# A change to a kernel

A Trainium2 kernel in raw Bass. Each change is traced through the code before it is run; then its result is given, and at the end why.

## The inputs

From the reference program:

~~~python
kernel_name = 'mk_pixart_seq_d2_seqx_r4_8d52cf'
~~~

The reference program's inputs, by name, type and shape:

~~~text
x: float32 [2, 1024, 256]
ctx_1024: float32 [2, 154, 256]
cond_1024: float32 [2, 256]
L0_xcond_Wq: float32 [256, 256]
L0_xcond_bq: float32 [256]
L0_xcond_Wkv: float32 [256, 512]
L0_xcond_bkv: float32 [512]
L0_xcond_Wp: float32 [256, 256]
L0_xcond_bp: float32 [256]
L0_xcond_Wss_q: float32 [256, 512]
L0_xcond_bss_q: float32 [512]
L0_xcond_Wss_kv: float32 [256, 512]
L0_xcond_bss_kv: float32 [512]
L1_xcond_ln_gamma: float32 [256]
L1_xcond_ln_beta: float32 [256]
L1_xcond_Wq: float32 [256, 256]
L1_xcond_Wk: float32 [256, 256]
L1_xcond_Wv: float32 [256, 256]
L1_xcond_router_W: float32 [768, 3]
L1_xcond_router_b: float32 [3]
L1_xcond_e_w1: float32 [3, 768, 512]
L1_xcond_e_b1: float32 [3, 512]
L1_xcond_e_w2: float32 [3, 512, 256]
L1_xcond_e_b2: float32 [3, 256]
L1_xcond_gate_w1: float32 [768, 256]
L1_xcond_gate_b1: float32 [256]
L1_xcond_gate_w2: float32 [256, 256]
L1_xcond_gate_b2: float32 [256]
L1_xcond_out_w: float32 [256, 256]
L1_xcond_out_b: float32 [256]
~~~

## The kernel

This version passes the check below. Parts that the changes do not touch are left out, as marked.

~~~python
from contextlib import ExitStack
import numpy as np
import concourse.bass as bass
from concourse import mybir
F32 = mybir.dt.float32
F32R = mybir.dt.float32r
I32 = mybir.dt.int32
ALU = mybir.AluOpType
ACT = mybir.ActivationFunctionType
AXX = mybir.AxisListType.X
P = 128
B, LQ, D = 2, 1024, 256
LK = 154
NH, DH = 16, 16
KC = D // P
CT = 512
NC = B * LQ // CT
CPB = NC // B
TJ = CT // P
GH = 4
NG = NH // GH
NU = NG + 1
GR = NC * NG
KP = 160
KT = LK - P
E, RH = 3, 512
HB = E * RH // P
GB = D // P
M1 = HB + GB
W1N = M1 * P
SC1 = LK + E
EPS = 1e-5
TAIL3 = 96
PAIR = ((slice(0, 64), slice(64, 128)), (slice(64, 128), slice(0, 64)))
# ... lines 35 to 41 stand in the diff
    _at += _w
SMW = _at
SHAPES = {
# ... lines 45 to 52 left out
def build(nc, dram, out):
    ctx = ExitStack()
    with ctx:
        def sem(name):
            return ctx.enter_context(nc.semaphore(name))
        def sb(name, shape, dt=F32, where=ctx):
            return where.enter_context(nc.sbuf_tensor(name, list(shape), dt))
        pair = ctx.enter_context(nc.psum_tensor("pair", [P, 2, 512], F32))
        bank = [ctx.enter_context(nc.psum_tensor(f"bank{i}", [P, 512], F32)) for i in range(6)]
# ... lines 62 to 74 stand in the diff
        ctxt = sb("ctx_sb", (P, 3, D), F32, pre0)
# ... lines 76 to 81 stand in the diff
        raw.close()
        w2l = sb("w2l", (P, HB, D), F32R)
        b2 = sb("b2", (P, E, D))
        ab1 = sb("ab1", (P, M1, B))
        kq = sb("kq", (P, KC, B, SC1))
        vf = sb("vf", (P, KC, B, KP))
        vt = sb("vt", (P, KC, B, 32))
        mr = sb("mr", (P, B, E, LK))
        cr = sb("cr", (P, B, E))
# ... lines 91 to 95 left out
        def sm(name, i=0, n=1):
            return small[:, SM[name][0] + i:SM[name][0] + i + n]
        ops = ExitStack()
        ctxT = sb("ctxT_sb", (P, KC, B, KP), F32, ops)
        pw = sb("pw", (P, 3, KC, D), F32, ops)
        pk = sb("pk", (P, KC, B, KP), F32, ops)
        outb = sb("outb_sb", (P, D), F32, ops)
# ... lines 103 to 111 left out
        sb("place", (P, KC, W1N))
        l0 = ExitStack()
        KRW, KKW = GH * LK, GH * P
        keys_ = sb("keys", (P, B, NG, KRW + KKW + 2 * P), F32R, l0)
        kr, kk = keys_[:, :, :, 0:KRW], keys_[:, :, :, KRW:KRW + KKW]
        kt = keys_[:, :, :, KRW + KKW:KRW + KKW + 2 * P].rearrange("p b g (s n) -> p b g s n", s=2)
        bp = sb("bp_sb", (P, D), F32, l0)
        wp = sb("wp_sb", (P, KC, D), F32, l0)
        wqh = sb("wqh", (P, KC, NG, P), F32R, l0)
        wql = sb("wql", (P, KC, NG, P), F32R, l0)
        ssc = sb("ssc", (P, 8, B), F32, l0)
        vmain = sb("vmain", (P, B, NH, 32), F32, l0)
        vtail = sb("vtail", (P, B, NG, P), F32, l0)
# ... lines 125 to 130 left out
        warm = sb("warm", (P, 1), F32, l0)
        csilu = sb("csilu", (P, KC, B), F32, l0)
# ... lines 133 to 150 stand in the diff
        mh, ml, mt = m_[:, :, 0, :], m_[:, :, 1, :], m_[0:TAIL3, :, 2, :]
        gw2 = sb("gw2_sb", (P, KC, D), F32, l1)
# ... lines 153 to 177 left out
        l1.close()
# ... lines 179 to 194 stand in the diff
        pj_d, qh_r, ql_r = sem("proj_done"), sem("qh_ready"), sem("ql_ready")
        s1_d, mx_d, nm_d = sem("rowscores_done"), sem("max_done"), sem("shift_added")
        st_d, ex_d, av_d, u_r = sem("keyscores_done"), sem("exp_done"), sem("av_done"), sem("u_ready")
        uz_d, z_r, zt_d, zt_r = sem("uz_done"), sem("z_ready"), sem("zt_done"), sem("zt_ready")
        wp_d, xb_r, x1_r = sem("wp_done"), sem("xb_ready"), sem("x1_ready")
        m_mm, mt_r, m_h, m_l = sem("m_mm"), sem("tail_keys_copied"), sem("m_hi"), sem("m_lo")
        l_r, l_t, nf_r, nh_r, nl_r = sem("l_ready"), sem("l_taken"), sem("nxf_ready"), sem("nxh_ready"), sem("nxl_ready")
        sc_d, nm1_r, e1_d, pn_r, w_t = sem("sc_done"), sem("nmx_ready"), sem("e1_done"), sem("pn_ready"), sem("w_taken")
        wh_r, w_r, lg_r, le_r, pr_r = sem("wh_ready"), sem("w_ready"), sem("lg_ready"), sem("le_ready"), sem("pr_ready")
        h_mm, h_r, g_mm, gz_r, th_r = sem("h_mm"), sem("h_ready"), sem("g_mm"), sem("gz_ready"), sem("th_ready")
        w2_r, hh_r, hl_r = sem("w2_split"), sem("hidden_hi"), sem("hidden_lo")
        y_mm, y_r, f_r, o_r = sem("y_mm"), sem("y_used"), sem("delta_ready"), sem("out_ready")
# ... lines 207 to 228 stand in the diff
                fill = [()] * 6
                first = list(front1(0))
                if c > 0 and gi < 2:
                    fill = [(s,) for t in (0, 1) for s in tile_steps(TJ * (c - 1) + 2 * gi + t)]
# ... lines 233 to 248 left out
                for i in () if c and gi < 2 else (2, 5) if gi == 2 else (0, 2, 4, 5) if c == 0 or gi == 3 and prep < len(PREP) - 6 else (0, 2, 5):
                    if i == (5 if gi == 2 else 2) and c >= CPB:
                        fill[i] += (("m", 2 * (c - CPB) + gi - 2), ("m_taken", 2 * (c - CPB) + gi - 2))
# ... lines 252 to 257 stand in the diff
                order += [fill[5]]
# ... lines 259 to 307 left out
        def l1_steps():
# ... lines 309 to 335 left out
            yield from products(NC - 1, HB - 1)
# ... lines 337 to 342 stand in the diff
            return [B_F[0][:, :], B_F[1][:, :]] if c else B_S
# ... lines 344 to 346 left out
        def walk(steps, parts):
            for s in steps:
                if s[0] in parts:
                    parts[s[0]](*s[1:])
        block = ctx.enter_context(nc.Block())
        @block.sync
        def _(sp):
# ... lines 354 to 366 stand in the diff
                if n == 1:
                    sp.wait_ge(prep_r, len(OPS))
# ... lines 369 to 385 left out
        def _(pool):
            count = [0]
            def link(ins):
                count[0] += 1
# ... lines 390 to 414 stand in the diff
                for j in (2 * half, 2 * half + 1):
                    n = TJ * c + j
                    pool.wait_ge(ln_r, n + 1)
                    g_.tensor_tensor(x[:, n, :], x[:, n, :], bp[:], ALU.add).then_inc(xb_r, 1)
# ... lines 419 to 432 left out
            def piece(i):
                o = slice(256 * i, 256 * i + 256)
                pool.wait_ge(ld_b[i], 16)
                g_.tensor_copy(w1h[:, :, o], stage[1][:]).then_inc(w1_r, 1)
                pool.wait_ge(w1_r, 2 * i + 1)
                g_.tensor_tensor(w1l[:, :, o], stage[1][:], w1h[:, :, o], ALU.subtract).then_inc(w1_r, 1)
                if i + 1 < NW1:
# ... lines 440 to 447 stand in the diff
            pool.wait_ge(m_h, m_hi(MTAIL))
# ... lines 449 to 454 left out
            def final(n):
                pool.wait_ge(f_r, n + 1)
                g_.tensor_tensor(x[:, n, :], x[:, n, :], acc[:, n % TJ, :], ALU.add).then_inc(o_r, 1)
            walk(l1_steps(), {"hsplit": hsplit, "final": final, "ln_stats": lambda c: newton(NC + c)})
        @block.scalar
        def _(act):
            def load(dst, name):
# ... lines 462 to 486 stand in the diff
                if c:
                    act.wait_ge(xl_r, 2 * (c - 1) + half + 1)
                o = 2 * P * half
# ... lines 490 to 515 stand in the diff
                act.wait_ge(pj_d, g + 1)
                if g == 0:
                    act.wait_ge(xq_0, 2)
                if g >= 2:
                    act.wait_ge(st_d, (GH + 1) * (g - 1))
                for s_, (r, low) in enumerate(PAIR):
                    A(xq[r, g % 2, s_, :], B_P[g % 2][r, :], ACT.Identity,
                      bias=small[r, SM["bq"][0] + g % NG:SM["bq"][0] + g % NG + 1]).then_inc(qh_r, 1)
            def keys(g, k):
                n = (GH + 1) * g + k
                act.wait_ge(st_d, n + 1)
# ... lines 527 to 540 stand in the diff
            def ztr(n):
# ... lines 542 to 581 left out
            def hidden(c, m):
# ... lines 583 to 588 left out
                else:
# ... lines 590 to 592 left out
                    dst = hid[:, q % 2, :]
                A(dst, B_H[n % 2][:, :], ACT.Silu, bias=ab1[:, m, c // CPB:c // CPB + 1]).then_inc(h_r, 1)
            def gate(n):
                act.wait_ge(gz_r, n + 1)
                if n >= TJ:
# ... lines 598 to 604 stand in the diff
        def _(dve):
            V = nc.vector
            count = [0]
            def link(ins):
                count[0] += 1
                ins.then_inc(dch, 1)
                dve.wait_ge(dch, count[0])
            def stats(tiles):
# ... lines 613 to 643 left out
            def xsplit(c, half):
                o = slice(2 * P * half, 2 * P * half + 2 * P)
                dve.wait_ge(xf_r, KC * (2 * c + half + 1))
                if c:
                    dve.wait_ge(pj_d, NG * c)
# ... lines 649 to 654 stand in the diff
            rsqrt(TJ, 3)
# ... lines 656 to 658 left out
            def adaln(half):
                dve.wait_ge(ss_mm, 2 - half)
                for i in (4 * half, 4 * half + 2):
                    ins = V.scalar_tensor_tensor(ssc[:, i:i + 2, :], SS_BANK[half][:, B * i:B * (i + 2)].rearrange("p (m b) -> p m b", b=B),
                                                 1.0 if i % 4 == 0 else 0.0, sm("bss", i, 2).unsqueeze(2).broadcast_to([P, 2, B]),
# ... lines 664 to 728 stand in the diff
                stats([(j, x[:, TJ * c + j, :]) for j in (2 * half, 2 * half + 1)])
            def chunk_rsqrt(c):
                guess().then_inc(rg_r, 1)
            def rows(g, q):
# ... lines 733 to 747 left out
            def uz(n):
# ... lines 749 to 753 left out
                V.tensor_tensor(z[:, n % 2, :].rearrange("p (h d) -> p h d", h=NH), heads[:, :, 0:DH],
                                rz[:].unsqueeze(2).broadcast_to([P, NH, DH]), ALU.mult).then_inc(z_r, 1)
            def wproj(n):
                dve.wait_ge(wp_d, n + 1)
                dve.wait_ge(xb_r, n + 1)
# ... lines 759 to 766 stand in the diff
                elif t[0] == "anchor_t":
                    m0 = 4 * t[1]
                    w = min(4, M1 - m0)
                    ins = V.tensor_tensor(ab1[:, m0:m0 + w, :], src[:, 0:32 * w].rearrange("p (m c) -> p m c", m=w)[:, :, 0:B],
                                          sm("b1", m0, w).unsqueeze(2).broadcast_to([P, w, B]), ALU.add)
# ... lines 772 to 786 stand in the diff
                    w = 2 - t[1]
                    dve.wait_ge(ld["outb"], 16)
                    ins = V.tensor_tensor(b2[:, 2 * t[1]:2 * t[1] + w, :], src[:, 0:w * D].rearrange("p (e n) -> p e n", e=w),
                                          outb[:].unsqueeze(1).broadcast_to([P, w, D]), ALU.add)
                else:
                    ins = V.tensor_tensor(cr[:], src[:, 0:B * E].rearrange("p (b e) -> p b e", b=B),
                                          sm("rb", 0, E).unsqueeze(1).broadcast_to([P, B, E]), ALU.add)
                ins.then_inc(prep_r, 1)
# ... lines 795 to 903 left out
            def final(n):
                c, j = divmod(n, TJ)
                dve.wait_ge(y_r, TJ * (E * c + E - 1) + j + 1)
                dve.wait_ge(th_r, n + 1)
                V.scalar_tensor_tensor(acc[:, j, :], th[:, j, :], 1.0, acc[:, j, :], ALU.add, ALU.mult).then_inc(f_r, 1)
# ... lines 909 to 915 stand in the diff
        @block.tensor
        def _(pe):
            mm = nc.tensor.matmul
            def same(column):
                return column.broadcast_to([P, P])
            def passes(dst, terms, first=True, last=True, free=False):
                for i, (a, b_) in enumerate(terms):
                    ins = mm(dst, a, b_, start=first and i == 0, stop=last and i == len(terms) - 1,
                             skip_group_check=free)
                return ins
# ... lines 926 to 935 stand in the diff
                w = P if t < 2 else 64
# ... lines 937 to 944 left out
            def xt(c, half):
                bank_ = ln_bank(c, half)
                if (c, half) != (0, 1):
                    take_tok(xf_r, KC * (2 * c + half + 1))
                for j in (2 * half, 2 * half + 1):
                    pe.wait_ge(ln_r, TJ * c + j + 1)
                    for k in range(KC):
                        ins = nc.tensor.transpose(bank_[:, 2 * P * k + P * (j % 2):2 * P * k + P * (j % 2) + P],
                                                  lnt[:, j, P * k:P * k + P], ident[:])
# ... lines 954 to 986 stand in the diff
                terms = [(wqh[:, k, gi, :], xh[:, k, :]), (wqh[:, k, gi, :], xl[:, k, :]), (wql[:, k, gi, :], xh[:, k, :])]
# ... lines 988 to 990 left out
            def rows(g, q):
# ... lines 992 to 999 stand in the diff
                    pe.wait_ge(mx_d, n)
# ... lines 1001 to 1004 left out
            def shift(g):
# ... lines 1006 to 1011 left out
            def keys(g, k):
# ... lines 1013 to 1038 stand in the diff
                for j in range(GH):
                    pe.wait_ge(ex_d, (GH + 1) * g + j + 1)
# ... lines 1041 to 1072 left out
            def prep(n):
# ... lines 1074 to 1088 left out
                elif t[0] == "w2":
                    pe.wait_ge(ld_a[4 + t[1]], 16)
                    pe.wait_ge(ld["outw"], 16)
# ... lines 1092 to 1097 stand in the diff
                    pe.wait_ge(ld["pwk" if t[0] == "pk" else "pwv"], 16)
                    ins = passes(bk_[:, 0:B * KP], [(w[:, k, P * t[1]:P * t[1] + P], ctxT[:, k].rearrange("p b n -> p (b n)"))
# ... lines 1100 to 1190 left out
            def part(c, m):
# ... lines 1192 to 1196 left out
                for j in range(TJ):
                    if r == 0 and q and j % 2 == 0:
                        pe.wait_ge(y_r, TJ * (E * c + e - 1) + j + 2)
                    hi, lo = hs[:, q % 3, 0, P * j:P * j + P], hs[:, q % 3, 1, P * j:P * j + P]
                    ins = passes(y_tile(j), [(hi, w2h[:, m, :]), (lo, w2h[:, m, :]), (hi, w2l[:, m, :])],
                                 first=r == 0 and j % 2 == 0, last=r == 3, free=True)
                ins.then_inc(y_mm, 1)
            rows_parts = {"uz": uz, "zt": ztr, "wp": wproj, "m": mpiece}
            front_parts = {"nxt": nxt, "score": score, "wtr": wtr}
            walk(l0_steps(), {"xt": xt, "val": val, "proj": proj, "rows": rows, "shift": shift, "keys": keys, "av": av, "prep": prep,
                              **rows_parts, **front_parts})
            walk(between_steps(), {**rows_parts, **front_parts})
            walk(l1_steps(), {"nxt": nxt, "score": score, "wtr": wtr, "hidden": hidden, "gate": gate, "part": part})
def laid_out(v):
# ... lines 1211 to 1213 left out
    x, ctx_, cond = f("x"), f("ctx_1024"), f("cond_1024")
    zeros = lambda *s: np.zeros(s, x.dtype)
# ... lines 1216 to 1223 left out
    bk, low, one = cols(twice(bkv[None, :D])[0]), (p % 32 >= DH)[:, None], (p % 32 == DH)[:, None]
    a["small"] = np.concatenate([np.asarray(v, dtype=np.float32) for v in (
# ... lines 1226 to 1243 stand in the diff
    a["ctxT"] = cT
    a["wss"] = chunks(np.concatenate([f("L0_xcond_Wss_q"), f("L0_xcond_Wss_kv")], axis=1)).reshape(P, KC, 8, P)
# ... lines 1246 to 1260 left out
    dram = {n: nc.dram_tensor(f"in_{n}", s, F32, kind="ExternalInput").ap() for n, s in SHAPES.items()}
# ... lines 1262 to 1265 left out
~~~

## The check

Each version is built for the chip and then run in the instruction-level simulator with its race detector on. The run must end, and the outputs must be finite and agree with the reference within bounds. A version can fail by a data race, a semaphore race, a deadlock, NaN or inf, wrong values, a read of memory that it has not written, or a refusal by the build. The simulator fills memory that was never written with NaN and refuses most reads of bytes that still belong to an earlier tile. The race detector takes semaphore waits and drains, with what follows from them, as order. Queue order serves between TensorE's matmuls and transposes, except in the row-tile case below; on another engine it does not order a compute instruction's write after an earlier compute instruction's read, whatever the distance. It also counts as data races, when nothing orders them, two engines on one PSUM bank and 32-partition quadrant, reads included; two matmuls from different row tiles of one tiling mode into one bank and quadrant; and two Pool instructions in which different Q7 cores both read or both write the same 16 partitions, the cores being counted from each operand's start partition. A wait on an engine's compute instruction covers its earlier compute instructions. Most reads of SBUF or PSUM bytes last written under another tensor's name are refused, padding included.

## Change 1, to the kernel above

~~~diff
--- before.py
+++ after.py
@@ -35,7 +35,7 @@
 SM = {}
 _at = 0
 for _n, _w in (("cond", KC * B), ("bss", 8), ("bq", NG), ("bk", NG), ("gamma", KC), ("beta", KC),
-               ("b1", M1), ("rb", E), ("bkl", NG), ("bkh", NG), ("m0", 1), ("m1", 1), ("m26", 1),
+               ("b1", M1), ("rb", E), ("bkl", NG), ("bkh", NG), ("m0", 1), ("m1", 1), ("mvt", GH),
                ("mrow", GH), ("mkey", 2), ("mtail", 2 * GH), ("rwn", KC * E),
                ("rwa", KC * E), ("rwe", KC * E), ("eb2", KC * E), ("cond4", KC * 32)):
     SM[_n] = (_at, _at + _w)
@@ -62,13 +62,16 @@
         B_S, B_P, B_ST, B_U, B_TOK = [pair[:, i, :] for i in range(2)], bank[0:2], bank[2:4], bank[4], bank[5]
         B_Y, B_G, B_SC, B_H, B_F = B_S, bank[0], bank[1], bank[2:4], bank[4:6]
         SS_BANK = [B_U, B_P[1]]
-        K_BANK = [B_ST[0], B_ST[1], B_P[0], B_P[1]]
-        V_BANK = [B_U, B_TOK, B_ST[0], B_ST[1]]
+        V_BANK = [B_U, B_TOK]
         M_BANK = [B_TOK] * 4 + [(B_H[0], B_H[1], B_G)[n % 3] for n in range(8)]
         x = sb("x_sb", (P, NC * TJ, D))
         small = sb("small_sb", (P, SMW))
         ident = sb("ident_sb", (P, P))
         negI = sb("negI", (P, P), F32R)
+        early = ExitStack()
+        zeros = sb("zeros", (P, 512), F32R, early)
+        kc1 = sb("kc1", (P, NG, 2, KP), F32R, early)
+        early.close()
         w1h = sb("w1h", (P, KC, W1N), F32R)
         w1l = sb("w1l", (P, KC, W1N), F32R)
         pre0 = ExitStack()
@@ -76,6 +79,7 @@
         vtf = sb("vtf", (P, D), F32, pre0)
         bv = sb("bv_sb", (P, D), F32, pre0)
         xkv = sb("xkv", (P, KC, B, KP), F32, pre0)
+        wk = sb("wk_sb", (P, KC, NG, P), F32, pre0)
         pre0.close()
         raw = ExitStack()
         w2 = sb("w2", (P, HB, D), F32, raw)
@@ -133,18 +137,20 @@
         outw = sb("outw_sb", (P, KC, D), F32, l0)
         pre = ExitStack()
         wss = sb("wss_sb", (P, KC, 8, P), F32, pre)
-        wk = sb("wk_sb", (P, KC, NG, P), F32, pre)
+        xkv4 = sb("xkv4", (P, KC, B, GH, 32), F32, pre)
+        kc0 = sb("kc0", (P, NG, 2, KP), F32R, pre)
+        wq = sb("wq_sb", (P, KC, NG, P), F32, pre)
+        pre.close()
+        pt = sb("pt", (P, GH + 1, CT), F32, l0)
+        u = sb("u", (P, NU, CT), F32, l0)
+        xq = sb("xq", (P, 2, 2, CT), F32R, l0)
+        pre = ExitStack()
         wv = sb("wv_sb", (P, KC, D), F32, pre)
-        wq = sb("wq_sb", (P, KC, NG, P), F32, pre)
-        xkv4 = sb("xkv4", (P, KC, B, GH, 32), F32, pre)
-        klo = sb("klo", (P, 2, B, LK), F32R, pre)
-        kc = sb("kc", (P, NG, 2, B, KP), F32R, pre)
+        klo = sb("klo", (P, 2, LK), F32R, pre)
         pre.close()
-        xq = sb("xq", (P, 2, 2, CT), F32R, l0)
         z = sb("z", (P, 2, D), F32, l0)
         zt = sb("zt", (P, 2, KC, P), F32, l0)
-        pt = sb("pt", (P, GH + 1, CT), F32, l0)
-        u = sb("u", (P, NU, CT), F32, l0)
+        kc = (kc0, kc1)
         l0.close()
         l1 = ExitStack()
         m_ = sb("m_ev", (P, B, 3, W1N), F32R, l1)
@@ -179,16 +185,17 @@
         ld = {n: sem(f"ld_{n}") for n in SHAPES if n not in ("x", "wss", "w1n", "w1a", "ew2T")}
         ld_ss = [sem("ld_wss_q"), sem("ld_wss_kv")]
         ld_x = [sem(f"ld_x{c}") for c in range(NC)]
-        NW1 = W1N // 256
+        NW1, PIECE0 = W1N // 256, 2
         PE_PIECES = [("w1a", i) for i in range(4)] + [("ew2T", i) for i in range(3)]
         ld_a, ld_b = [sem(f"ld_piece{i}") for i in range(7)], [sem(f"ld_w1n{i}") for i in range(NW1)]
         stored = sem("stored")
-        kc_0, xq_0 = sem("key_pads_cleared"), sem("query_low_rows_cleared")
+        kc_0, xq_0, warm_r = sem("key_pads_cleared"), sem("query_low_rows_cleared"), sem("zeros_ready")
         silu_d, ss_mm, ss_r = sem("silu_done"), sem("ss_mm"), sem("ss_ready")
         zeroed, neg_r, wq_r = sem("zeroed"), sem("neg_ready"), sem("wq_split")
         cl_r, cl_t, xkv_r, x4_r, ones_r = sem("ctx_ln"), sem("ctx_t"), sem("xkv_ready"), sem("xkv4_ready"), sem("ones_ready")
         kg1_r = sem("lo_rows_hi")
         k_mm, kh_r, kg_r, v_mm, v_r = sem("k_mm"), sem("kh_ready"), sem("kg_ready"), sem("v_mm"), sem("v_ready")
+        vf_r = sem("value_features_ready")
         kr_r, kk_r, kt_r = sem("row_keys_ready"), sem("key_blocks_ready"), sem("key_tails_ready")
         prep_mm, prep_r, w1_r = sem("prep_mm"), sem("prep_ready"), sem("w1_split")
         ln_r, ln_t, xf_r, xh_r, xl_r = sem("ln_ready"), sem("ln_taken"), sem("xf_ready"), sem("xh_ready"), sem("xl_ready")
@@ -207,22 +214,19 @@
         rg_r, rs_r = sem("rsqrt_guess"), sem("rsqrt_ready")
         dch, pch = sem("vector_chain"), sem("pool_chain")
         ANCHOR = [[("anchor", i), ("anchor_t", i)] for i in range(4)]
-        OPS = [("pk", 0), ("v", 0), ("pk", 1), ("v", 1), ("kq", 0), ("b2", 0), ("kq", 1), ("b2", 1)]
+        OPS = [("pk", 0), ("v", 0), ("pk", 1), ("v", 1), ("kq", 0), ("kq", 1), ("b2", 0), ("b2", 1)]
         W2P = [[("w2", i, hf) for hf in range(2)] for i in range(3)]
-        PREP = OPS + [*ANCHOR[0], ("mr", 0), *ANCHOR[1], ("mr", 1), *ANCHOR[2], ("cr",), *ANCHOR[3],
+        PREP = OPS + [("k1", 0), ("k1", 1), *ANCHOR[0], ("mr", 0), *ANCHOR[1], ("mr", 1), *ANCHOR[2], ("cr",), *ANCHOR[3],
                       *W2P[0], *W2P[1], *W2P[2]]
         PI = {t: n for n, t in enumerate(PREP)}
         def tile_steps(n):
             return ("uz", n), ("zt", n), ("wp", n)
         def l0_steps():
-            yield from (("proj", 0, 0), ("proj", 0, 1))
-            for q in range(TJ):
-                yield ("rows", 0, q)
-                yield ("val", q)
-            yield ("shift", 0)
-            yield from (("proj", 1, 0), ("proj", 1, 1))
-            yield ("place", 1)
-            prep = 0
+            yield from (("kc", 0), ("kr", 0, 0), ("proj", 0, 0), ("proj", 0, 1), ("kc", 1), ("wq", 1))
+            yield from (("rows", 0, 0), ("val", 0), ("prep", 0), ("kk", 0, 0), ("rows", 0, 1), ("kc", 2), ("prep", 1))
+            yield from (("rows", 0, 2), ("kc", 3), ("prep", 2), ("rows", 0, 3), ("val", 1), ("kr", 0, 1), ("prep", 3))
+            yield from (("shift", 0), ("proj", 1, 0), ("proj", 1, 1), ("kk", 0, 1), ("prep", 4), ("prep", 5))
+            prep = 6
             for g in range(GR):
                 c, gi = divmod(g, NG)
                 n, m = g + 1, g + 2
@@ -252,6 +256,9 @@
                     elif prep < len(PREP):
                         fill[i] += (("prep", prep),)
                         prep += 1
+                if g in (2, 3):
+                    for i in range(3):
+                        fill[2 * i] += (("second", 3 * (g - 2) + i),)
                 more = n < GR
                 order = [("keys", g, 0), more and ("rows", n, 0), ("keys", g, 1), fill[0], ("keys", g, 2), more and ("rows", n, 1), ("keys", g, 3), fill[1], ("keys", g, 4), more and ("rows", n, 2), fill[2], m < GR and ("proj", m, 0), more and ("rows", n, 3), fill[3], ("av", g), fill[4], more and ("shift", n), m < GR and ("proj", m, 1)] if gi != 2 else [
                          ("keys", g, 0), more and ("rows", n, 0), ("keys", g, 1), fill[0], ("keys", g, 2), more and ("rows", n, 1), ("keys", g, 3), fill[1], ("keys", g, 4), more and ("rows", n, 2), fill[2], more and ("rows", n, 3), fill[3], ("av", g), fill[4], more and ("shift", n), m < GR and ("proj", m, 0), m < GR and ("proj", m, 1)]
@@ -337,6 +344,8 @@
         LAST = TJ * (NC - 1)
         def tok_bank(n, step):
             return B_TOK if n < LAST else (B_TOK, B_U)[(3 * (n - LAST) + step) % 2]
+        def key_psum(gi):
+            return B_ST[gi // 2][:, KP * (gi % 2):KP * (gi % 2) + LK]
         def ln_bank(c, half):
             return B_S[0] if (c, half) == (0, 1) else B_TOK
         def feat(c):
@@ -354,13 +363,21 @@
             def load(dst, name):
                 sp.dma_start(dst, dram[name]).then_inc(ld[name], 16)
             load(small[:], "small")
-            for half in (1, 0):
-                sp.dma_start(wss[:, :, 4 * half:4 * half + 4, :], dram["wss"][:, :, 4 * half:4 * half + 4, :]).then_inc(ld_ss[half], 16)
-                if half:
-                    load(wk[:], "wk")
+            sp.dma_start(wss[:, :, 4:8, :], dram["wss"][:, :, 4:8, :]).then_inc(ld_ss[1], 16)
+            load(ident[:], "ident")
+            load(wk[:], "wk")
+            sp.dma_start(wss[:, :, 0:4, :], dram["wss"][:, :, 0:4, :]).then_inc(ld_ss[0], 16)
+            load(wq[:], "wq")
             load(wv[:], "wv")
             load(bv[:], "bv")
+            load(ctxT[:], "ctxT")
+            load(pw[:, 1], "pwk")
+            load(pw[:, 2], "pwv")
+            load(pw[:, 0], "pwqT")
+            load(outw[:], "outw")
+            load(outb[:], "outb")
             load(wp[:], "wp")
+            load(bp[:], "bp")
             for c in range(1, NC):
                 sp.dma_start(x[:, TJ * c:TJ * c + TJ, :], dram["x"][:, TJ * c:TJ * c + TJ, :]).then_inc(ld_x[c], 16)
             for n, (name, i) in enumerate(PE_PIECES):
@@ -390,25 +407,27 @@
                 ins.then_inc(pch, 1)
                 pool.wait_ge(pch, count[0])
             g_ = nc.gpsimd
+            g_.memset(kc0[:, :, :, LK:KP].bitcast(F32), 0.0).then_inc(kc_0, 1)
+            g_.memset(kc1[:, :, :, LK:KP].bitcast(F32), 0.0).then_inc(kc_0, 1)
+            pool.wait_ge(kc_0, 2)
+            g_.memset(xq[64:P, :, 0, :].bitcast(F32), 0.0).then_inc(xq_0, 1)
+            pool.wait_ge(xq_0, 1)
+            g_.memset(xq[0:64, :, 1, :].bitcast(F32), 0.0).then_inc(xq_0, 1)
+            pool.wait_ge(xq_0, 2)
             g_.memset(nm[:].bitcast(F32), 0.0).then_inc(zeroed, 1)
-            g_.memset(kc[:, :, :, :, LK:KP].bitcast(F32), 0.0).then_inc(kc_0, 1)
             link(g_.memset(vmain[:], 0.0))
             g_.memset(vmain[:, :, :, DH:DH + 1], 1.0).then_inc(zeroed, 1)
             g_.memset(vtail[:], 0.0).then_inc(zeroed, 1)
             pool.wait_ge(zeroed, 3)
             pool.wait_ge(ld["small"], 16)
-            for j in range(GH):
-                r = slice(32 * j, 32 * j + 32)
-                link(g_.tensor_copy(vtail[r, :, :, 32 * j + DH:32 * j + DH + 1].rearrange("p b g o -> p (b g) o"),
-                                    small[r, SM["m26"][0]:SM["m26"][1]].unsqueeze(1).broadcast_to([32, B * NG, 1])))
-            pool.wait_ge(ss_mm, 2)
-            g_.memset(xq[GH * 16:P, :, 0, :].bitcast(F32), 0.0).then_inc(xq_0, 1)
-            pool.wait_ge(xq_0, 1)
-            g_.memset(xq[0:GH * 16, :, 1, :].bitcast(F32), 0.0).then_inc(xq_0, 1)
-            pool.wait_ge(xq_0, 2)
+            link(g_.tensor_copy(vtail[:].rearrange("p b g (j n) -> p (b g) j n", j=GH)[:, :, :, DH:DH + 1],
+                                sm("mvt", 0, GH).unsqueeze(1).unsqueeze(3).broadcast_to([P, B * NG, GH, 1])))
             g_.tensor_copy(kq[:, :, :, LK:SC1], sm("rwn", 0, KC * E).rearrange("p (k e) -> p k e", k=KC)
                            .unsqueeze(2).broadcast_to([P, KC, B, E])).then_inc(ones_r, 1)
             pool.wait_ge(ones_r, 1)
+            pool.wait_ge(xkv_r, KC * B)
+            g_.tensor_copy(xkv4[:].rearrange("p k b a n -> p (k b) a n"), xkv[:, :, :, P:KP].rearrange("p k b n -> p (k b) n")
+                           .unsqueeze(2).broadcast_to([P, KC * B, GH, 32])).then_inc(x4_r, 1)
             def xb(c, half):
                 if (c, half) == (0, 0):
                     pool.wait_ge(ld["bp"], 16)
@@ -440,8 +459,12 @@
                     pool.wait_ge(w1_r, 2 * i + 2)
                     pool.dma_start(stage[1][:], dram["w1n"][:, :, 256 * (i + 1):256 * (i + 2)]).then_inc(ld_b[i + 1], 16)
             def av(g):
-                if g < NW1:
-                    piece(g)
+                if g == PIECE0 + 2:
+                    pool.wait_ge(kr_r, 3 * GH)
+                    pool.wait_ge(kk_r, 3 * GH)
+                    pool.wait_ge(kt_r, 6)
+                if 0 <= g - PIECE0 < NW1:
+                    piece(g - PIECE0)
             pool.wait_ge(ln_t, 2)
             pool.dma_start(stage[1][:], dram["w1n"][:, :, 0:256]).then_inc(ld_b[0], 16)
             walk(l0_steps(), {"xt": xb, "keys": first_xb, "av": av, "rsqrt": newton, "ln_stats": lambda c: newton(NC + c)})
@@ -462,25 +485,16 @@
                 act.dma_start(dst, dram[name]).then_inc(ld[name], 16)
             load(ctxt[:], "ctx")
             act.dma_start(x[:, 0:TJ, :], dram["x"][:, 0:TJ, :]).then_inc(ld_x[0], 16)
-            load(ident[:], "ident")
-            load(wq[:], "wq")
             A = nc.scalar.activation
             act.wait_ge(ld["small"], 16)
             A(csilu[:], small[:, 0:KC * B].rearrange("p (k b) -> p k b", k=KC), ACT.Silu).then_inc(silu_d, 1)
-            load(bp[:], "bp")
-            load(ctxT[:], "ctxT")
-            load(pw[:, 0], "pwqT")
-            load(pw[:, 1], "pwk")
-            load(pw[:, 2], "pwv")
-            load(outw[:], "outw")
-            load(outb[:], "outb")
+            A(warm[:], sm("bq"), ACT.Exp)
             act.wait_ge(ss_r, 1)
             act.wait_ge(cl_t, 1)
-            for k in range(KC):
-                for b in range(B):
-                    for dst, o, w in ((0, P * b, P), (P, B * P + 32 * b, 32)):
-                        A(xkv[:, k, b, dst:dst + w], B_S[k][:, o:o + w], ACT.Identity, bias=ssc[:, 6 + k, b:b + 1],
-                          scale=ssc[:, 4 + k, b:b + 1]).then_inc(xkv_r, 1)
+            for b in range(B):
+                for k in range(KC):
+                    A(xkv[:, k, b, :], B_S[k][:, KP * b:KP * b + KP], ACT.Identity, bias=ssc[:, 6 + k, b:b + 1],
+                      scale=ssc[:, 4 + k, b:b + 1]).then_inc(xkv_r, 1)
             def xt(c, half):
                 b = c // CPB
                 act.wait_ge(ln_t, 2 * c + half + 1)
@@ -490,26 +504,51 @@
                 for k in range(KC):
                     A(xf[:, k, o:o + 2 * P], ln_bank(c, half)[:, 2 * P * k:2 * P * k + 2 * P], ACT.Identity, bias=ssc[:, 2 + k, b:b + 1],
                       scale=ssc[:, k, b:b + 1]).then_inc(xf_r, 1)
-            for gi in range(NG):
+            def key_parts(b, gi, src):
+                if b == 0 and gi >= 2:
+                    act.wait_ge(kg_r, gi - 1)
+                elif b:
+                    act.wait_ge(kg_r, NG + gi // 2 if gi >= 2 else NG - 1 + gi)
+                if b and gi == 3:
+                    act.wait_ge(prep_r, 1 + PI[("k1", 0)])
+                A(klo[:, gi % 2], src, ACT.Identity, bias=sm("bkl", gi), scale=sm("m1")).then_inc(kg1_r, 1)
+                for s_, (r, low) in enumerate(PAIR):
+                    A(kc[b][low, gi, s_, 0:LK], src[r], ACT.Identity, bias=small[r, SM["bkh"][0] + gi:SM["bkh"][0] + gi + 1],
+                      scale=small[r, SM["m0"][0]:SM["m0"][1]]).then_inc(kh_r, 1)
+            def kc_(gi):
                 act.wait_ge(k_mm, gi + 1)
-                k4 = K_BANK[gi][:, 0:B * KP].rearrange("p (b n) -> p b n", b=B)[:, :, 0:LK]
-                if gi >= 2:
-                    act.wait_ge(kg_r, gi - 1)
-                A(klo[:, gi % 2], k4, ACT.Identity, bias=sm("bkl", gi), scale=sm("m1")).then_inc(kg1_r, 1)
-                for s_, (r, low) in enumerate(PAIR):
-                    A(kc[low, gi, s_, :, 0:LK], k4[r], ACT.Identity, bias=small[r, SM["bkh"][0] + gi:SM["bkh"][0] + gi + 1],
-                      scale=small[r, SM["m0"][0]:SM["m0"][1]]).then_inc(kh_r, 1)
-                if gi == 1:
-                    act.wait_ge(ss_r, 2)
-                    xt(0, 0)
-                    xt(0, 1)
-            A(warm[:], sm("bq"), ACT.Exp)
-            def blocks(b):
-                act.wait_ge(kc_0, 1)
-                act.wait_ge(kg_r, NG)
+                key_parts(0, gi, key_psum(gi))
+            def blocks(b, part):
+                g0, g1 = ((0, 1), (1, NG))[part]
+                act.wait_ge(kc_0, 2)
+                act.wait_ge(kg_r, g1)
                 for j in range(GH):
-                    A(kk[:, b, :, P * j:P * j + P], kc[:, :, j // 2, b, 0:P], ACT.Copy, scale=sm("mkey", j % 2)).then_inc(kk_r, 1)
-            blocks(0)
+                    A(kk[:, 0, g0:g1, P * j:P * j + P], kc0[:, g0:g1, j // 2, 0:P], ACT.Copy, scale=sm("mkey", j % 2)).then_inc(kk_r, 1)
+            def second(j):
+                if j < GH:
+                    act.wait_ge(kg_r, NG + 2)
+                    act.wait_ge(prep_r, 1 + PI[("k1", 1)])
+                    A(kk[:, 1, :, P * j:P * j + P], kc1[:, :, j // 2, 0:P], ACT.Copy, scale=sm("mkey", j % 2)).then_inc(kk_r, 1)
+            def prep(n):
+                t, src = PREP[n], B_TOK
+                if t[0] not in ("pk", "v", "kq", "k1"):
+                    return
+                act.wait_ge(prep_mm, n + 1)
+                v4 = src[:, 0:B * KP].rearrange("p (b n) -> p b n", b=B)
+                if t[0] == "pk":
+                    A(pk[:, t[1]], v4, ACT.Copy).then_inc(prep_r, 1)
+                elif t[0] == "kq":
+                    A(kq[:, t[1], :, 0:LK], v4[:, :, 0:LK], ACT.Copy, scale=D ** -0.5).then_inc(prep_r, 1)
+                elif t[0] == "v":
+                    A(vf[:, t[1]], v4, ACT.Copy).then_inc(vf_r, 1)
+                    act.wait_ge(vf_r, t[1] + 1)
+                    A(vt[:, t[1]], v4[:, :, P:KP], ACT.Copy).then_inc(prep_r, 1)
+                else:
+                    for gi in (2 * t[1], 2 * t[1] + 1):
+                        key_parts(1, gi, v4[:, gi % 2, 0:LK])
+            act.wait_ge(ss_r, 2)
+            xt(0, 0)
+            xt(0, 1)
             def proj(g, k):
                 if k < KC - 1:
                     return
@@ -527,14 +566,15 @@
                 if k == 0 and g:
                     act.wait_ge(av_d, g)
                 if n == 0:
-                    act.wait_ge(v_r, 2 * B)
+                    act.wait_ge(v_r, B)
                 A(pt[:, k, :], B_ST[n % 2][:, :], ACT.Exp, scale=DH ** -0.5).then_inc(ex_d, 1)
             def av(g):
                 c = g // NG
                 act.wait_ge(av_d, g + 1)
                 if g == 0:
-                    act.wait_ge(kr_r, B)
-                    act.wait_ge(kt_r, B)
+                    act.wait_ge(kr_r, 2 * GH)
+                    act.wait_ge(kt_r, 4)
+                    act.wait_ge(wq_r, 4)
                 if g >= NU:
                     act.wait_ge(uz_d, TJ * ((g - NU) // NG + 1))
                 A(u[:, g % NU, :], B_U[:, :], ACT.Copy).then_inc(u_r, 1)
@@ -598,7 +638,7 @@
                     act.wait_ge(o_r, n - TJ + 1)
                 A(th[:, n % TJ, :], gz[:, n % 2, :], ACT.Tanh, scale=0.5).then_inc(th_r, 1)
             first = {"m_taken": mpiece, "nxf": nxf_, "exp": exp, "wsplit": wsplit, "router": router}
-            walk(l0_steps(), {"xt": xt, "place": blocks, "proj": proj, "keys": keys, "av": av, "zt": ztr, **first})
+            walk(l0_steps(), {"xt": xt, "kc": kc_, "kk": blocks, "second": second, "prep": prep, "proj": proj, "keys": keys, "av": av, "zt": ztr, **first})
             walk(between_steps(), {"zt": ztr, **first})
             walk(l1_steps(), {"nxf": nxf_, "exp": exp, "wsplit": wsplit, "router": router, "hidden": hidden, "gate": gate})
         @block.vector
@@ -649,6 +689,7 @@
                 V.tensor_copy(xh[:, :, o], xf[:, :, o]).then_inc(xh_r, 1)
                 dve.wait_ge(xh_r, 2 * c + half + 1)
                 V.tensor_tensor(xl[:, :, o], xf[:, :, o], xh[:, :, o], ALU.subtract).then_inc(xl_r, 1)
+            V.memset(zeros[:].bitcast(F32), 0.0).then_inc(warm_r, 1)
             link(V.memset(mv[:], 1.0))
             dve.wait_ge(ld["ctx"], 16)
             stats([(TJ + t, ctxt[0:P if t < 2 else 64, t, :]) for t in range(3)])
@@ -664,65 +705,71 @@
                                                  ALU.add, ALU.add)
                 ins.then_inc(ss_r, 1)
             dve.wait_ge(ld["small"], 16)
-            adaln(1)
             dve.wait_ge(ld_x[0], 16)
             stats([(j, x[:, j, :]) for j in range(TJ)])
+            adaln(1)
             rsqrt(0, TJ)
             norm(0, 0)
             norm(0, 1)
-            dve.wait_ge(ld["wq"], 16)
-            V.tensor_copy(wqh[:], wq[:]).then_inc(wq_r, 1)
-            dve.wait_ge(wq_r, 1)
-            V.tensor_tensor(wql[:], wq[:], wqh[:], ALU.subtract).then_inc(wq_r, 1)
             adaln(0)
+            def wq_split(part):
+                o = slice(0, 1) if part == 0 else slice(1, NG)
+                dve.wait_ge(ld["wq"], 16)
+                V.tensor_copy(wqh[:, :, o], wq[:, :, o]).then_inc(wq_r, 1)
+                dve.wait_ge(wq_r, 2 * part + 1)
+                V.tensor_tensor(wql[:, :, o], wq[:, :, o], wqh[:, :, o], ALU.subtract).then_inc(wq_r, 1)
+            wq_split(0)
+            xsplit(0, 0)
+            xsplit(0, 1)
             dve.wait_ge(ld["ident"], 16)
             V.tensor_scalar(negI[:], ident[:], -1.0, None, ALU.mult).then_inc(neg_r, 1)
-            dve.wait_ge(xkv_r, 2 * KC * B)
-            for k in range(KC):
-                ins = V.tensor_copy(xkv4[:, k, :, :, :], xkv[:, k, :, P:KP].unsqueeze(2).broadcast_to([P, B, GH, 32]))
-            ins.then_inc(x4_r, 1)
-            for gi in range(NG):
-                dve.wait_ge(kh_r, 2 * gi + 2)
-                dve.wait_ge(kg1_r, gi + 1)
-                k4 = K_BANK[gi][:, 0:B * KP].rearrange("p (b n) -> p b n", b=B)[:, :, 0:LK]
+            dve.wait_ge(kc_0, 2)
+            def key_low(b, gi, src):
+                n = NG * b + gi
+                dve.wait_ge(kh_r, 2 * n + 2)
+                dve.wait_ge(kg1_r, n + 1)
                 for s_, (r, low) in enumerate(PAIR):
-                    ins = V.scalar_tensor_tensor(kc[r, gi, s_, :, 0:LK], k4[r], small[r, SM["bk"][0] + gi:SM["bk"][0] + gi + 1],
+                    ins = V.scalar_tensor_tensor(kc[b][r, gi, s_, 0:LK], src[r], small[r, SM["bk"][0] + gi:SM["bk"][0] + gi + 1],
                                                  klo[r, gi % 2], ALU.add, ALU.subtract)
-                ins.then_inc(kg_r, 1)
-                if gi == 1:
-                    xsplit(0, 0)
-                    xsplit(0, 1)
-            dve.wait_ge(kg_r, NG)
-            dve.wait_ge(kc_0, 1)
-            def place(b):
+                return ins
+            def kc_(gi):
+                key_low(0, gi, key_psum(gi)).then_inc(kg_r, 1)
+            def row_keys(b, g0, g1, j):
+                V.tensor_scalar(kr[:, b, g0:g1, LK * j:LK * j + LK], kc[b][:, g0:g1, j // 2, 0:LK], sm("mrow", j), None,
+                                ALU.mult).then_inc(kr_r, 1)
+            def tail_keys(b, g0, g1, s_):
+                V.tensor_tensor(kt[:, b, g0:g1, s_, :].rearrange("p g (j n) -> p g j n", j=GH),
+                                kc[b][:, g0:g1, s_, P:KP].unsqueeze(2).broadcast_to([P, g1 - g0, GH, 32]),
+                                sm("mtail", GH * s_, GH).unsqueeze(1).unsqueeze(3).broadcast_to([P, g1 - g0, GH, 32]),
+                                ALU.mult).then_inc(kt_r, 1)
+            def place(b, part):
+                g0, g1 = ((0, 1), (1, NG))[part]
+                dve.wait_ge(kg_r, g1)
                 for j in range(GH):
-                    ins = V.tensor_scalar(kr[:, b, :, LK * j:LK * j + LK], kc[:, :, j // 2, b, 0:LK], sm("mrow", j), None, ALU.mult)
-                ins.then_inc(kr_r, 1)
+                    row_keys(0, g0, g1, j)
                 for s_ in range(2):
-                    ins = V.tensor_tensor(kt[:, b, :, s_, :].rearrange("p g (j n) -> p g j n", j=GH),
-                                          kc[:, :, s_, b, P:KP].unsqueeze(2).broadcast_to([P, NG, GH, 32]),
-                                          sm("mtail", GH * s_, GH).unsqueeze(1).unsqueeze(3).broadcast_to([P, NG, GH, 32]), ALU.mult)
-                ins.then_inc(kt_r, 1)
-            place(0)
-            def val(n):
-                b, tail = n % B, n // B
-                src = V_BANK[n]
-                if n == 0:
+                    tail_keys(0, g0, g1, s_)
+            def second(i):
+                dve.wait_ge(kg_r, NG + 2)
+                dve.wait_ge(prep_r, 1 + PI[("k1", 1)])
+                if i < GH:
+                    row_keys(1, 0, NG, i)
+                else:
+                    tail_keys(1, 0, NG, i - GH)
+            def val(b):
+                src = V_BANK[b]
+                if b == 0:
                     dve.wait_ge(ld["bv"], 16)
                     dve.wait_ge(zeroed, 3)
-                dve.wait_ge(v_mm, n + 1)
-                if not tail:
-                    V.tensor_tensor(vmain[:, b, :, 0:DH], src[:, 0:D].rearrange("p (h d) -> p h d", h=NH),
-                                    bv[:].rearrange("p (h d) -> p h d", h=NH), ALU.add).then_inc(v_r, 1)
-                else:
-                    link(V.tensor_tensor(vtf[:], src[:, 0:D], bv[:], ALU.add))
-                    for j in range(GH):
-                        r = slice(32 * j, 32 * j + 32)
-                        ins = V.tensor_scalar(vtail[r, b, :, 32 * j:32 * j + DH],
-                                              vtf[r, :].rearrange("p (g j d) -> p g j d", g=NG, j=GH)[:, :, j, :],
-                                              small[r, SM["m26"][0]:SM["m26"][1]], None, ALU.mult)
-                    ins.then_inc(v_r, 1)
-                    dve.wait_ge(v_r, n + 1)
+                    dve.wait_ge(ones_r, 1)
+                dve.wait_ge(v_mm, b + 1)
+                V.tensor_tensor(vmain[:, b, :, 0:DH], src[:, 0:D].rearrange("p (h d) -> p h d", h=NH),
+                                bv[:].rearrange("p (h d) -> p h d", h=NH), ALU.add)
+                link(V.tensor_tensor(vtf[:], src[:, D:2 * D], bv[:], ALU.add))
+                V.tensor_tensor(vtail[:, b, :, :].rearrange("p g (j n) -> p g j n", j=GH)[:, :, :, 0:DH],
+                                vtf[:].rearrange("p (g j d) -> p g j d", g=NG, j=GH),
+                                sm("mvt", 0, GH).unsqueeze(1).unsqueeze(3).broadcast_to([P, NG, GH, DH]),
+                                ALU.mult).then_inc(v_r, 1)
             def chunk_stats(c, half):
                 if half == 0:
                     dve.wait_ge(ld_x[c], 16)
@@ -759,8 +806,14 @@
                 V.tensor_tensor(x[:, n, :], tok_bank(n, 2)[:, 0:D], x[:, n, :], ALU.add).then_inc(x1_r, 1)
             def prep(n):
                 t = PREP[n]
+                if t[0] in ("pk", "v", "kq"):
+                    return
                 dve.wait_ge(prep_mm, n + 1)
                 src = B_TOK
+                if t[0] == "k1":
+                    key_low(1, 2 * t[1], src[:, 0:LK]).then_inc(kg_r, 1)
+                    key_low(1, 2 * t[1] + 1, src[:, KP:KP + LK]).then_inc(prep_r, 1)
+                    return
                 if t[0] == "anchor":
                     w = 32 * min(4, M1 - 4 * t[1])
                     ins = V.tensor_copy(anr[0:w, :], src[0:w, 0:P])
@@ -772,15 +825,6 @@
                 elif t[0] == "w2":
                     r = 4 * t[1] + 2 * t[2]
                     ins = V.tensor_copy(w2[:, r:r + 2, :], src[:, :].rearrange("p (r n) -> p r n", r=2))
-                elif t[0] == "pk":
-                    ins = V.tensor_copy(pk[:, t[1]], src[:, 0:B * KP].rearrange("p (b n) -> p b n", b=B))
-                elif t[0] == "kq":
-                    ins = V.tensor_scalar(kq[:, t[1], :, 0:LK], src[:, 0:B * KP].rearrange("p (b n) -> p b n", b=B)[:, :, 0:LK],
-                                          D ** -0.5, None, ALU.mult)
-                elif t[0] == "v":
-                    v4 = src[:, 0:B * KP].rearrange("p (b n) -> p b n", b=B)
-                    link(V.tensor_copy(vf[:, t[1]], v4))
-                    ins = V.tensor_copy(vt[:, t[1]], v4[:, :, P:KP])
                 elif t[0] == "mr":
                     ins = V.tensor_copy(mr[:, t[1]], src[:, 0:E * LK].rearrange("p (e n) -> p e n", e=E))
                 elif t[0] == "b2":
@@ -909,7 +953,7 @@
             front_parts = {"ln_stats": ln_stats, "ln": ln, "nxf": nxsplit, "score": score, "weights": weights, "wsplit": wsplit,
                            "router": router}
             out_parts = {"uz": uz, "wp": wproj, "m_taken": mpiece}
-            walk(l0_steps(), {"val": val, "place": place, "stats": chunk_stats, "rsqrt": chunk_rsqrt, "norm": norm, "split": xsplit, "rows": rows, "shift": shift, "prep": prep,
+            walk(l0_steps(), {"kc": kc_, "kr": place, "wq": wq_split, "second": second, "val": val, "stats": chunk_stats, "rsqrt": chunk_rsqrt, "norm": norm, "split": xsplit, "rows": rows, "shift": shift, "prep": prep,
                               **out_parts, **front_parts})
             walk(between_steps(), {**out_parts, **front_parts})
             walk(l1_steps(), {"gate": gate, "w2_split": w2_split, "hsplit": hsplit, "bias": bias, "sum": expert_sum, "final": final, **front_parts})
@@ -926,10 +970,18 @@
             def ss(half):
                 for m in range(4 * half, 4 * half + 4):
                     ins = passes(SS_BANK[half][:, B * m:B * m + B], [(wss[:, k, m, :], csilu[:, k, :]) for k in range(KC)])
+                    if m % 4 == 1:
+                        keep_warm(1)
                 ins.then_inc(ss_mm, 1)
+            def keep_warm(n):
+                for _ in range(n):
+                    mm(B_P[0][:, :], zeros[:, 0:P], zeros[:, :], start=True, stop=True)
+            pe.wait_ge(warm_r, 1)
+            keep_warm(13)
             pe.wait_ge(ld_ss[1], 16)
             pe.wait_ge(silu_d, 1)
             ss(1)
+            keep_warm(2)
             pe.wait_ge(ld["ident"], 16)
             for t in range(3):
                 pe.wait_ge(cl_r, t + 1)
@@ -954,33 +1006,31 @@
                 ins.then_inc(ln_t, 1)
             pe.wait_ge(ld_ss[0], 16)
             ss(0)
+            keep_warm(1)
+            def key_proj(b, gi, dst):
+                return passes(dst, [(wk[:, k, gi, :], xkv[:, k, b, :]) for k in range(KC)])
             pe.wait_ge(ld["wk"], 16)
-            pe.wait_ge(xkv_r, 2 * KC * B)
-            for g in range(NG):
-                passes(K_BANK[g][:, 0:B * KP],
-                       [(wk[:, k, g, :], xkv[:, k, :, :].rearrange("p b n -> p (b n)")) for k in range(KC)]).then_inc(k_mm, 1)
-                if g == 1:
-                    xt(0, 0)
-                    xt(0, 1)
-            def val(n):
-                b, tail = n % B, n // B
-                if n == 0:
+            pe.wait_ge(xkv_r, KC)
+            key_proj(0, 0, B_ST[0][:, 0:KP]).then_inc(k_mm, 1)
+            pe.wait_ge(xkv_r, KC * B)
+            xt(0, 0)
+            xt(0, 1)
+            for gi in range(1, NG):
+                key_proj(0, gi, B_ST[gi // 2][:, KP * (gi % 2):KP * (gi % 2) + KP]).then_inc(k_mm, 1)
+            def val(b):
+                if b == 0:
                     pe.wait_ge(ld["wv"], 16)
                     pe.wait_ge(x4_r, 1)
                     pe.wait_ge(ss_r, 2)
-                elif n == 1:
+                else:
                     take_tok(v_r, 2)
-                else:
-                    pe.wait_ge(kg_r, n - 1)
-                passes(V_BANK[n][:, 0:D],
-                       [((xkv4[:, k, b, :, :].rearrange("p a n -> p (a n)") if tail else xkv[:, k, b, 0:P]), wv[:, k, :])
-                        for k in range(KC)]).then_inc(v_mm, 1)
+                passes(V_BANK[b][:, 0:D], [(xkv[:, k, b, 0:P], wv[:, k, :]) for k in range(KC)])
+                passes(V_BANK[b][:, D:2 * D], [(xkv4[:, k, b, :, :].rearrange("p a n -> p (a n)"), wv[:, k, :])
+                                               for k in range(KC)]).then_inc(v_mm, 1)
             def proj(g, k):
                 c, gi = divmod(g, NG)
-                if g == 0:
-                    pe.wait_ge(wq_r, 2)
                 if g < 2:
-                    pe.wait_ge(kg_r, g + 3)
+                    pe.wait_ge(wq_r, 2 * g + 2)
                 else:
                     pe.wait_ge(ql_r, 2 * (g - 1))
                 pe.wait_ge(xl_r, 2 * (c + 1))
@@ -992,8 +1042,8 @@
                 c, gi = divmod(g, NG)
                 n = TJ * g + q
                 pe.wait_ge(qh_r, 2 * g + 2)
-                if gi == 0 and q == 0 and c % CPB == 0:
-                    pe.wait_ge(kr_r, c // CPB + 1)
+                if q == 0 and g in (0, 1, GR // B):
+                    pe.wait_ge(kr_r, GH * (1 + g if g < 2 else 3))
                 if n == 0:
                     pe.wait_ge(xq_0, 2)
                 if n:
@@ -1013,26 +1063,26 @@
                 c, gi = divmod(g, NG)
                 b = c // CPB
                 n = (GH + 1) * g + k
-                if k == 0 and g % (NC * NG // B) == 0:
-                    pe.wait_ge(kk_r, GH * (b + 1))
+                if k == 0 and g in (0, 1, GR // B):
+                    pe.wait_ge(kk_r, GH * (1 + g if g < 2 else 3))
                 if k in (0, 2):
                     pe.wait_ge(ql_r, 2 * g + 1 + k // 2)
                 if n == 0:
-                    pe.wait_ge(v_r, 2 * B)
+                    pe.wait_ge(kg_r, NG)
                 if n >= 2:
                     pe.wait_ge(ex_d, n - 1)
                 if k < GH:
                     terms = [(kk[:, b, gi, P * k:P * k + P], xq[:, g % 2, k // 2, :])]
                 else:
-                    if g % (NC * NG // B) == 0:
-                        pe.wait_ge(kt_r, b + 1)
+                    if g in (0, 1, GR // B):
+                        pe.wait_ge(kt_r, 2 * (1 + g if g < 2 else 3))
                     terms = [(kt[:, b, gi, s, :], xq[:, g % 2, s, :]) for s in range(2)]
                 passes(B_ST[n % 2][:, :], terms).then_inc(st_d, 1)
             def av(g):
                 c, gi = divmod(g, NG)
                 b = c // CPB
                 if g == 0:
-                    pe.wait_ge(v_r, 2 * B)
+                    pe.wait_ge(v_r, B)
                     pe.wait_ge(ones_r, 1)
                 else:
                     pe.wait_ge(u_r, g)
@@ -1092,6 +1142,9 @@
                     for r in range(2):
                         o = P * (2 * t[2] + r)
                         ins = passes(bk_[:, D * r:D * r + D], [(st[:, k, o:o + P], outw[:, k, :]) for k in range(KC)])
+                elif t[0] == "k1":
+                    for gi in (2 * t[1], 2 * t[1] + 1):
+                        ins = key_proj(1, gi, bk_[:, KP * (gi % 2):KP * (gi % 2) + KP])
                 elif t[0] in ("pk", "v"):
                     pe.wait_ge(ld["ctxT"], 16)
                     w = pw[:, 1 if t[0] == "pk" else 2]
@@ -1226,18 +1279,17 @@
         chunks(cond.T).reshape(P, -1), cols(bss), cols(twice(f("L0_xcond_bq")[None])[0]), bk,
         cols(f("L1_xcond_ln_gamma")), cols(f("L1_xcond_ln_beta")), cols(w1r), rep(f("L1_xcond_router_b")),
         np.where(low, bk, 0), np.where(low, 0, bk) + one,
-        1 - low, low, (p % 32 < KT)[:, None],
+        1 - low, low, np.stack([(p // 32 == j) & (p % 32 < KT) for j in range(GH)], axis=1),
         np.stack([p // 32 == j for j in range(GH)], axis=1), np.stack([p // 32 % 2 == i for i in range(2)], axis=1),
         np.stack([(p // 32 % 2 == j % 2) & (j // 2 == s) for s in range(2) for j in range(GH)], axis=1),
         chunks(rw[0:D]).reshape(P, -1), chunks(rw[2 * D:]).reshape(P, -1),
         chunks(rw[D:2 * D]).reshape(P, -1), chunks(f("L1_xcond_e_b2").T).reshape(P, -1),
         np.pad(chunks(cond.T), ((0, 0), (0, 0), (0, 32 - B))).reshape(P, -1))], axis=1)
     a["ident"] = np.eye(P, dtype=np.float32)
-    ct = zeros(P, 3, D)
+    ct = zeros(3 * P, D)
     for b in range(B):
-        ct[:, b] = ctx_[b, 0:P]
-        ct[32 * b:32 * b + KT, 2] = ctx_[b, P:]
-    a["ctx"] = ct
+        ct[KP * b:KP * b + LK] = ctx_[b]
+    a["ctx"] = ct.reshape(3, P, D).transpose(1, 0, 2)
     cT = zeros(P, KC, B, KP)
     for b in range(B):
         cT[:, :, b, 0:LK] = chunks(ctx_[b].T)
~~~

### Trace

1. Hunks in order.
- SM: `m26` (1 column) becomes `mvt` (GH columns), matched in `laid_out`.
- PSUM names: `K_BANK` is gone and `V_BANK` has two entries.
- SBUF: `zeros` and `kc1` lie under `w1h`. `wk` moves to pre0. `xkv4`, `kc0` and `wq` go under `pt`/`u`; `wv` and `klo` go under `z`/`zt`.
- Semaphores: `warm_r`, `vf_r`; and a number, `PIECE0`.
- Steps: new `kc`, `kr`, `kk`, `wq`, `second` and `k1`, and a new prep order.
- `key_psum` packs two key groups per bank of `B_ST`.
- Sync and scalar loads are reordered.
- Pool: pads, the `xq` clear, `vtail` ones, the `xkv4` copy, and `piece` delayed by 2.
- Scalar: `xkv` copies, `key_parts`, `blocks`, `second`, `prep`.
- Vector: `wq_split`, `key_low`, `place`, `second`, `val`.
- Tensor: `keep_warm`, `key_proj`, new wait values.
- Host: `ctx` packed at `KP*b`.

2. Space under `w1h`. W1N = 14*128 = 1792, so one k row is 7168 bytes. `zeros` takes bytes 0..2048 and `kc1` takes 2048..7168, that is columns 512..1791 of k = 0. `piece(0)` and `piece(1)` write columns 0..511, over `zeros`. Is `zeros` still being read? Its readers are the `keep_warm` matmuls, all before `xt(0,1)` on TensorE, and Pool passes `pool.wait_ge(ln_t, 2)` first. `piece(2)` reaches `kc1` at g = 4, after `kr_r` 12, `kk_r` 12 and `kt_r` 6. The counts are 4+4+4, 4+4+4 and 2+2+2, so those waits mean every reader of `kc1` has finished.

3. Space under `pt`/`u`. `wss` 8192 + `xkv4` 2048 = 10240 = `pt`. `kc0` 5120 + `wq` 4096 lie inside `u` (10240). The first `pt` write waits `v_r` 2, which follows the last reads of `xkv4` and `wss`. The first `u` write waits `av_d` 1, `kr_r` 8, `kt_r` 4 and `wq_r` 4. Is ScalarE's own read of `kc0` in `blocks(0, 1)` ordered before its `u` write? `av(0)` on TensorE waits `ex_d`, whose exps come after `blocks(0, 1)`, and ScalarE then waits `av_d`. That chain orders it.

4. `pre0`: 3072 + 1024 + 1024 + 2560 + 4096 = 11776 bytes, under `w2`'s 12288. `w2` is first written by prep `w2`, after `prep_mm` passes both `k1` steps. `wk` is dead by then. In l0 the part after `outw` stays 32768 bytes, so no space refusal is in sight.

5. `keep_warm` writes `B_P[0]`, while `ss` uses `B_P[1]` and `B_U`. The next user of `B_P[0]` is `proj(0)` on the same TensorE queue. Nothing else reads that bank earlier, and `zeros` is written before `warm_r`.

6. The first keys in PSUM. `key_psum(0)` is `B_ST[0][:, 0:154]` and `key_psum(1)` is `B_ST[0][:, 160:314]`. Both lie in one 2 KiB bank, on all four quadrants. TensorE runs:
- `key_proj(0, 0, B_ST[0][:, 0:KP]).then_inc(k_mm, 1)`, giving `k_mm` = 1;
- `pe.wait_ge(xkv_r, KC * B)`, then `xt(0,0)` and `xt(0,1)`, giving `ln_t` = 2;
- `for gi in range(1, NG): key_proj(...)`, whose gi = 1 writes `B_ST[0]` columns 160..319.

The printed loop has no wait before gi = 1. ScalarE finishes `xt(0,1)` on `ln_t` 2, then `kc_(0)` does `act.wait_ge(k_mm, gi + 1)` with gi = 0, a wait for 1. It then reads `B_ST[0]` for `klo` and `kc0`.

7. Does anything order that ScalarE read against TensorE's gi = 1 write? Write before read would need `k_mm` 2, but the wait is for 1. Read before write would need TensorE to wait on `kg1_r`, `kh_r` or `kg_r` before gi = 1. Its last waits there are `xkv_r` 4 and those inside `xt`: `ln_r`, and at most an earlier owner of `B_TOK`. `kc_` runs after ScalarE's `xt` calls, so none of those can cover it. The Trainium skill's PSUM page says two engines on one bank and quadrant at once collide even at disjoint columns. The stated check counts this pair as a data race.

8. Are VectorE and ScalarE also at odds there? `key_low(0, 0, ...)` waits `kh_r` 2 and `kg1_r` 1, then reads `B_ST[0]`. ScalarE's `kc_(1)` waits only `k_mm` 2, since `key_parts` with b = 0 and gi < 2 waits no `kg_r`. Between the two on ScalarE stands `proj(0)`, waiting `pj_d` 1 and `xq_0` 2. TensorE's `proj(0)` needs `wq_r` 2 and `xl_r` 2, both incremented before VectorE's walk starts. The former `kg_r` wait in `proj` is removed. So VectorE's read for gi = 0 and ScalarE's read for gi = 1 are unordered on one bank. For gi = 2 and 3 the waits are `kg_r` 1 and 2, so gi = 3 does not wait for VectorE's gi = 2 read (`kg_r` 3) in `B_ST[1]`.

9. The same question for prep `k1`. Both groups stand in `B_TOK`. ScalarE for b = 1, gi = 0 waits `kg_r` 3, and gi = 1 waits `kg_r` 4, already reached by the b = 0 keys. VectorE reads gi = 0 of `B_TOK` after `kh_r` 10 and `kg1_r` 5, while ScalarE reads gi = 1. The gi = 3 arm waits `kg_r` 5 and `prep_r` 9, neither of which covers VectorE's gi = 2 read (`kg_r` 6). These are unordered reads as well.

10. Counts: `prep_r` gets one increment per prep, now from two engines. Whether the token rule serialises them depends on unprinted lines of TensorE's `prep`. `kg_r` ends at 6, and `second` waits `NG + 2` = 6 and `prep_r` 10. Preps 6..9 run in g = 0, before `second` at g = 2. No wait without a supplier shows, so a deadlock is not indicated.

11. Values: `ctx` rows at 160*b give columns `KP * b` of `B_S[k]`, matching the `xkv` read. `mvt` masks partition block j below 26 rows, as the old `m26` did by slices. Pool's `vtail` ones come before VectorE's writes through `ones_r`. The arithmetic looks consistent.

12. Weighing: the certain fault is the missing order on `B_ST[0]`, met first between TensorE's gi = 1 key matmul and ScalarE's `kc_(0)` read. The ScalarE/VectorE pairs on `B_ST` and `B_TOK` follow. None depends on timing in a detector that takes semaphore waits and drains as order. The forecast is a data race by PSUM bank conflict.

Verdict before the run: it fails with a data race (chance of passing: 12 in 100).

### Result

The version failed with a data race.

~~~text
PsumBankConflict: PSUM bank conflict (core 0): Activation READ(bank2) and the earlier PE WRITE(bank2) both use PSUM bank 4, partitions 0-31, and nothing orders them: the earlier instruction is PE instruction #52 and engine Activation is only synchronized with PE instructions through #50.
Prior Instruction I-2992 :  PE Matmult out=[dt.float32@bank2_set+160:[[512, 128], [1, 160]]] in=[dt.float32@xkv_set+320:[[640, 128], [1, 160]], dt.float32@wk_sb_set+640:[[1024, 128], [1, 128]]] start_tensor_calc=False stop_tensor_calc=True tile_size=(128, 128) tile_position=(0, 0)  update:S[k_mm]++1
Current Instruction I-524 : ACT Activation wait:S[k_mm]>=1 out=[dt.float32r@klo_set:[[308, 128], [1, 154]]] in=[dt.float32@bank2_set:[[512, 128], [1, 154]], dt.float32@small_sb_set+41:[[157, 128], [1, 1]], dt.float32@small_sb_set+50:[[157, 128], [1, 1]], 0] func=ActivationFunctionType.Identity  update:S[lo_rows_hi]++1
~~~

## Trying a fix

Steps 6 and 7 found it: the write at bank2+160 is the gi = 1 key matmul, and ScalarE's `klo` read waits only `k_mm` 1. A repair must finish each pair of writes first, and order the unordered reads of steps 8 and 9.

~~~diff
--- before.py
+++ after.py
@@ -506,8 +506,6 @@
                       scale=ssc[:, k, b:b + 1]).then_inc(xf_r, 1)
             def key_parts(b, gi, src):
-                if b == 0 and gi >= 2:
-                    act.wait_ge(kg_r, gi - 1)
-                elif b:
-                    act.wait_ge(kg_r, NG + gi // 2 if gi >= 2 else NG - 1 + gi)
+                if b or gi:
+                    act.wait_ge(kg_r, NG + (gi + 1) // 2 if b else gi)
                 if b and gi == 3:
                     act.wait_ge(prep_r, 1 + PI[("k1", 0)])
@@ -517,5 +515,5 @@
                       scale=small[r, SM["m0"][0]:SM["m0"][1]]).then_inc(kh_r, 1)
             def kc_(gi):
-                act.wait_ge(k_mm, gi + 1)
+                act.wait_ge(k_mm, 2 * (gi // 2) + 2)
                 key_parts(0, gi, key_psum(gi))
             def blocks(b, part):
~~~

`k_mm` 2 and 4 cover both writes of each `B_ST` bank, and VectorE inherits that through `kh_r`. `kg_r` 1, 3, 5 and 6 put VectorE's even-group read before ScalarE's odd-group read. Every awaited increment comes from an earlier step, so no deadlock is expected. The remaining risk is a second fault behind the first, in the moved tensors or in left-out lines such as the token rule; that keeps the chance below certainty. Chance of passing: 77 in 100.

The patched version failed with a data race.

~~~text
RaceCondition: Single-core race (core 0)
WRITE(nm) without proper synchronization with prior op WRITE(nm) which is Pool instruction #9, but this WRITE is only synchronized with Pool instructions through #8.
Prior Instruction I-113 :  PL Memset wait:S[query_low_rows_cleared]>=2 out=[dt.float32@nm_set:[[1024, 128], [1, 1024]]] mode=Const constant=0  update:S[zeroed]++1
Current Instruction I-1406 : DVE TensorReduce wait:S[rowscores_done]>=1 out=[dt.float32r@nm_set+16:[[1024, 128], [32, 4]]] in=[dt.float32@pair_set:[[1024, 128], [512, 2], [154, 2], [1, 154]]] op=AluOpType.max axis=AxisListType.X  update:S[max_done]++1
~~~

### A second try, on top of the first

The bank fault is gone; a fault it hid now shows. VectorE's first row maximum writes `nm`, which Pool instruction #9, the memset with the first `zeroed` increment, also writes. Before change 1, Pool cleared `nm` before the key pads, so VectorE's wait on `kc_0` covered it. Change 1 puts `g_.memset(nm[:].bitcast(F32), 0.0)` after the pad and `xq` memsets, whose last wait is only #8, and walks `("rows", 0, 0)` before `("val", 0)`, where VectorE first waits `zeroed` 3. The message's coverage through #8 likely comes through TensorE's wait for `xq_0` 2. A repair must make VectorE wait for `zeroed` before its walk. Beside `dve.wait_ge(kc_0, 2)` one wait restores the lost order, and count 3 leaves no uncounted increment.

~~~diff
--- before.py
+++ after.py
@@ -723,4 +723,5 @@
             V.tensor_scalar(negI[:], ident[:], -1.0, None, ALU.mult).then_inc(neg_r, 1)
             dve.wait_ge(kc_0, 2)
+            dve.wait_ge(zeroed, 3)
             def key_low(b, gi, src):
                 n = NG * b + gi
~~~

The wait for `zeroed` 3 stands before VectorE's walk, so it covers the `nm` memset for every row maximum, and TensorE inherits it through `mx_d`. Pool's memsets up to the third increment depend on nothing but Pool itself, so the wait cannot deadlock. No space or count changes. What remains is the chance of another order that the old Pool or TensorE waits gave by accident, perhaps in left-out lines. Chance of passing: 73 in 100.

The patched version passed the check.

The check passed, so the printed waits are enough for it; the patched version was not run on a chip. The patch cures both faults. It gives up the overlap of the group 1 matmul with the reads of group 0. Group 2 waits `kg_r` 2, more than its bank needs. No run tested the `kg_r` hunk alone.

Corrections: "from an earlier step": `kg_r` 5 and 6 come within the same `k1` preps. "walks": `rows` 0 stood before `val` 0 already. "last wait is only #8": the message prints the `xq_0` wait on the memset itself. "must", in both tries: TensorE could instead wait for the readers of group 0 before its gi = 1 matmul, and Pool could clear `nm` before the pads again.

## Why change 1 failed

The first rule, that two engines on one bank and quadrant need an order even at disjoint columns, stands in the check, the message and the Trainium skill's PSUM page. Before the change each key group had its own entry of `K_BANK`, four different banks, so TensorE could run ahead of the readers.

The second rule: a wait on an engine's compute instruction covers its earlier compute instructions, not its later ones. Moving the pad memsets in front of the `nm` memset therefore emptied `dve.wait_ge(kc_0, ...)` of an order that it had given only by position.

A chip is exposed to the first fault too: by that page an overlap in time raises `PSUM_COLLISION`, status 1004, and colliding reads mostly return wrong data. Whether this pair overlaps on a chip is not run.

The trace in hindsight. Steps 6 and 7 decided the first fault. The second was missed: step 1 lists Pool's pads and `xq` clear, but no step asks which waits had relied on the old place of the `nm` memset.

One false word stands in step 4: "stays 32768 bytes". The new part after `outw` is 32768, but the old peak was the `pre` group: 8192 + 4096 + 2048 + 4096 + 2048 + 2464 + 10240 = 33184, so the need shrank.

Steps 8 and 9 named ScalarE against VectorE on `B_ST` and `B_TOK`; no message reports them. The patched version orders both: `kg_r` 1 and 3 on `B_ST`, 5 and 6 on `B_TOK`. Step 10 left token serialisation on unprinted lines; the pass agrees with it but does not show those lines.

To carry over. When results that had a PSUM bank each are packed into one bank, check that every reader is ordered against every matmul into that bank, not only the one that wrote its columns: the reader waits for the matmul, or the matmul waits for the reader. Check that two reading engines are ordered too. When instructions on one engine change places, check again what each wait on them used to cover.
